# Graph convolutions, neighbour aggregation, masked graph attention, hop and framelet layers

A Trainium2 kernel in raw Bass, and a series of changes to it. Each change is traced through the code, then its result is given.

The kernel is written in raw engine programs: `block.sync` loads, PE, ACT, DVE and Pool each run their own stream, and semaphores with running counts are the only order between them. Products with the adjacency matrix run in eight chunks of 512 rows, with operands split into high and low f16 parts scaled by `SPLIT`. The attention layer walks 32 blocks of 128 queries with four heads each, and every `phase` of eight steps interleaves scores, exponentials, turned weights and weighted values of neighbouring heads over the eight PSUM banks. For the next block, PE turns `x` and forms the skip term and the queries in bank 7 or 6, from which DVE (`take_xr`) and ACT (`halve_queries`) read. `Count.link` makes DVE wait for its own last instruction, and `enter` and `leave` keep that count right across the `Fori` loop.

## The inputs

The reference program's inputs, by name, type and shape:

~~~text
x: float32 [4096, 128]
adj: float32 [4096, 4096]
L0_gnn_W1: float32 [128, 128]
L0_gnn_b1: float32 [128]
L0_gnn_W2: float32 [128, 128]
L0_gnn_b2: float32 [128]
L1_gnn_Wq: float32 [128, 128]
L1_gnn_bq: float32 [128]
L1_gnn_Wk: float32 [128, 128]
L1_gnn_bk: float32 [128]
L1_gnn_Wv: float32 [128, 128]
L1_gnn_bv: float32 [128]
L1_gnn_Ws: float32 [128, 128]
L1_gnn_bs: float32 [128]
L1_gnn_Wb: float32 [384, 1]
L2_gnn_W: float32 [128, 128]
L2_gnn_b: float32 [128]
L3_gnn_d_list: float32 [3, 4096]
L3_gnn_weight: float32 [128, 128]
L3_gnn_filt: float32 [3, 4096]
L3_gnn_bias: float32 [128]
~~~

## The kernel

This version passes the check below. Parts that the changes do not touch are left out, as marked.

~~~python
from contextlib import ExitStack
import concourse.bass as bass
from concourse import mybir
from concourse.alu_op_type import AluOpType as ALU
ds = bass.ds
N, F, P = 4096, 128, 128
NB = N // P
CH = 512
BPC = CH // P
NCH = N // CH
TQ = 4
TC = NB // TQ
K_NEAR = 4
HEADS, C = 4, 32
JD = 3
LN_EPS = 1e-5
SPLIT = 64.0
MASKED = -1e30
ATT_SCALE = 1.0 / float(C) ** 0.5
GRP = 1024
NG = N // GRP
EXP = 1024
STEPS = NB // 4
DVE_STEPS = [1, 4, 6]
ACT_STEPS = [t for t in range(STEPS) if t not in DVE_STEPS]
S_RING = 2
T_RING = 4
LAG = 3
K_AGG1, K_AGG2, K_HOP1, K_HOP2, K_FRM1, K_FRM2 = range(6)
class Count:
    def __init__(self, eng, sem):
        self.eng, self.sem, self.base, self.turn, self.n = eng, sem, 0, None, 0
    def link(self, ins):
        self.n += 1
        ins.then_inc(self.sem, 1)
        self.eng.wait_ge(self.sem, self.value())
    def value(self):
        if self.turn is None:
            return self.base + self.n
        i, first, per_turn = self.turn
        return i * per_turn + (self.base + self.n - first * per_turn)
    def enter(self, i, first, per_turn):
        self.base, self.n, self.turn = self.base + self.n, 0, (i, first, per_turn)
    def leave(self, turns):
        _, _, per_turn = self.turn
        assert self.n == per_turn, (self.n, per_turn)
        self.base, self.n, self.turn = self.base + turns * per_turn, 0, None
def graph_layers_kernel(nc, x, adj, W1, b1, W2, b2, Wq, bq, Wk, bk, Wv, bv, Ws, bs, Wb, Wh, bh,
                        d_list, Wf, filt, bf, out):
    f32, bf16, f16, u32 = mybir.dt.float32, mybir.dt.bfloat16, mybir.dt.float16, mybir.dt.uint32
    ACT = mybir.ActivationFunctionType
    X_AX = mybir.AxisListType.X
    adjT = nc.dram_tensor("adjT_tiles", (NCH * TQ * P, 2 * TC * CH), f16).ap()
    gtab = nc.dram_tensor("scaled_x_rows", (N, F), f32).ap()
    ctx = ExitStack()
    with ctx:
        def sb(name, shape, dt=f32):
            return ctx.enter_context(nc.sbuf_tensor(name, shape, dt))
        def sem(name):
            return ctx.enter_context(nc.semaphore(name))
        RES = TQ - 1
        xres = sb("xres", [P, NB * F])
        XA = sb("XA", [P, NB * F])
# ... lines 64 to 113 left out
        e_c, e_q = e_cq[:, 0:CH], e_cq[:, CH:2 * CH]
        e_sum = sb("e_sum", [P, BPC])
        e_var = sb("e_var", [P, BPC])
        e_std = sb("e_std", [P, BPC])
        oc = sb("oc", [P, 2, CH])
        xst = sb("xst", [P, 2, F])
        xTst = sb("xTst", [P, 2, P])
        q_full = sb("q_full", [P, 2, P])
        q_hi = sb("q_hi", [P, 2, P], f16)
# ... lines 123 to 132 left out
        cat_t = oc[:, 0, 0:3 * F]
        gate_z = sb("gate_z", [P, 1])
        gate_e = sb("gate_e", [P, 1])
        gate_b = sb("gate_b", [P, 1])
        att = sb("att", [P, F])
        xr_new = oc[:, 1, 0:F]
        o_sum = oc[:, 1, F:2 * F]
        st6 = sb("st6", [P, 6])
        mv = sb("mv", [P, 2])
        mv_all = sb("mv_all", [P, NB, 2])
        a_std = sb("a_std", [P, NB])
        a_rstd = sb("a_rstd", [P, NB])
        PS = ctx.enter_context(nc.psum_tensor("PS", [P, 8 * CH], f32))
        def bank(b):
            return PS[:, b * CH:(b + 1) * CH]
        R2h = R2[:, :].bitcast(f16)
        zT = [R2h[:, 0:N], R2h[:, N:2 * N]]
        scaled_x = R2[:, N:2 * N]
        XA16 = XA[:, :].bitcast(f16)
        XB16 = maskb[:, :, :].rearrange("p s n -> p (s n)").bitcast(f16)
        op_A = [XA16[:, 0:N], XA16[:, N:2 * N]]
# ... lines 154 to 159 left out
        V = XA
        W_1, W_2, W_H, W_F, W_Q, W_K, W_V, W_S = (w_sb[:, i, :] for i in range(8))
        B_1, B_2, B_H, B_F, B_V, B_S = (bias_sb[:, i, :] for i in range(6))
        weight_of = [W_1, W_2, W_H, W_H, W_F, ident[:, :]]
        operand_of = [op_A, op_A, op_A, op_B, op_A, op_B]
        def by_block(ap):
            return ap.rearrange("p (b f) -> p b f", f=F)
        def over_blocks(vec):
            return vec.unsqueeze(1).to_broadcast([P, BPC, F])
        def over_features(vec, n=BPC, f=F):
            return vec.unsqueeze(2).to_broadcast([P, n, f])
        consts_in = sem("consts_in")
        made = sem("made")
# ... lines 173 to 217 left out
        v_taken = sem("v_taken")
        k_ready = sem("k_ready")
        k_halved = sem("k_halved")
        k_stacked = sem("k_stacked")
        mask_rows_in = sem("mask_rows_in")
        mask_ready = sem("mask_ready")
        xst_ready = sem("xst_ready")
        xT_turned = sem("xT_turned")
        xT_copied = sem("xT_copied")
        xr_taken = sem("xr_taken")
        q_ready = sem("q_ready")
        q_halved = sem("q_halved")
        q_stacked = sem("q_stacked")
        s_ready = sem("s_ready")
        s_taken = sem("s_taken")
        max_ready = sem("max_ready")
        exp_done = sem("exp_done")
        pt_ready = sem("pt_ready")
        pt_by_act = sem("pt_by_act")
        pt_by_dve = sem("pt_by_dve")
        o_ready = sem("o_ready")
        o_copied = sem("o_copied")
        o_turned = sem("o_turned")
        gate_in = sem("gate_in")
        gate_exp = sem("gate_exp")
        avar_ready = sem("avar_ready")
        astd_ready = sem("astd_ready")
        att_done = sem("att_done")
        att_kept = sem("att_kept")
        passed = sem("passed")
        act_link = sem("act_link")
        dve_link = sem("dve_link")
        def loads_before(k, q):
            return NCH * k if k <= K_HOP1 or q >= RES else NCH * K_HOP1 + (NCH - 1) * (k - K_HOP1)
        def is_kept(k, q):
            return k >= K_HOP1 and q < RES
        N_CONSTS = 0
        consts = []
        consts.append((by_block(xres[:, :]), x.rearrange("(b p) f -> p b f", p=P)))
        for i, w in enumerate((W1, W2, Wh, Wf, Wq, Wk, Wv, Ws)):
            consts.append((w_sb[:, i, :], w))
# ... lines 259 to 266 left out
        N_CONSTS = 16 * len(consts)
        N_MADE = 14
        def apart(eng):
            eng.sem_inc(passed, 1)
        block = ctx.enter_context(nc.Block())
        @block.sync
        def _(sp):
# ... lines 274 to 276 left out
            def load_rows(j, q):
                src = adj[ds(j * CH, CH), q * TC * P:(q + 1) * TC * P]
                sp.dma_start(tiles[:, q % 2, :].rearrange("p (b m) -> p b m", b=BPC),
                             src.rearrange("(b p) m -> p b m", p=P)).then_inc(rows_in[q % 2], 16)
# ... lines 281 to 292 left out
            def load_tile(j, q):
                sp.dma_start(tiles16[:, q, :, :, :].rearrange("p a c n -> p (a c n)"),
                             adjT[ds((j * TQ + q) * P, P), :]).then_inc(tile_in[q], 16)
            def slot_free(k, j, q):
                if q < RES:
                    sp.wait_ge(tile_used[q], j + (loads_before(k, q) - (1 if is_kept(k, q) else 0)))
                else:
                    sp.wait_ge(y_ready, j + NCH * k)
            def load_rest(k):
                with sp.Fori(1, NCH) as j:
                    for q in range(TQ):
                        slot_free(k, j, q)
                        apart(sp)
                        load_tile(j, q)
# ... lines 307 to 324 left out
            def load_mask_rows(b):
                sp.dma_start(adj_rows[:, :], adj[ds(b * P, P), :]).then_inc(mask_rows_in, 16)
            sp.wait_ge(att_done, 1)
            load_mask_rows(0)
            with sp.Fori(1, NB) as b:
# ... lines 330 to 332 left out
            def keep_tile(q):
                sp.dma_start(kept[q].rearrange("p a c n -> p (a c n)"), adjT[q * P:(q + 1) * P, :])\
                    .then_inc(kept_in[q], 16)
# ... lines 336 to 348 left out
        def _(pool):
            pool.memset(ident[:, :], 0.0).then_inc(made, 1)
            pool.wait_ge(made, 1)
            pool.affine_select(out=ident[:, :], in_=ident[:, :], compare_op=ALU.not_equal, fill=1.0,
                               base=0, pattern=[[-1, P]], channel_multiplier=1).then_inc(made, 1)
            fills = [(eps_ln, LN_EPS), (zero1, 0.0), (neg_half, -0.5 * SPLIT ** 2), (ones3, 1.0)]
            fills += [(lo_q[C * r:C * (r + 1)], -1.0 if r >= 2 else 0.0) for r in range(4)]
            fills += [(lo_k[C * r:C * (r + 1)], -1.0 if r % 2 else 0.0) for r in range(4)]
            for n, (t, value) in enumerate(fills):
                pool.wait_ge(made, n + 2)
                pool.memset(t[:, :], value).then_inc(made, 1)
            pool.wait_ge(table_out, 16)
            def gather(b, s):
                pool.tensor_copy(idx_st[:, s, :], near_idx[:, ds(b * K_NEAR, K_NEAR)])\
                    .then_inc(idx_staged, 1)
                pool.wait_ge(idx_staged, b + 1)
                apart(pool)
                for n in range(K_NEAR):
                    pool.indirect_dma_start(
                        out=gat[:, s, n, :], out_offset=None, in_=gtab[:, :],
                        in_offset=bass.IndirectOffsetOnAxis(ap=idx_st[:, s, n:n + 1], axis=0),
                    ).then_inc(rows_gathered[s], 16)
            gather(0, 0)
            gather(1, 1)
            with pool.Fori(1, NB // 2) as i:
                for s in range(2):
                    b = i * 2 + s
                    pool.wait_ge(u_ready, b - 1)
                    pool.wait_ge(rows_gathered[s], i * (16 * K_NEAR))
                    gather(b, s)
            pool.wait_ge(k_stacked, NCH * HEADS)
            def stage_x(b, s):
                pool.tensor_copy(xst[:, s, :], xres[:, ds(b * F, F)]).then_inc(xst_ready, 1)
            def mask(b, s):
                pool.wait_ge(mask_rows_in, b * 16 + 16)
                apart(pool)
                pool.tensor_scalar(maskb[:, s, :], adj_rows[:, :], 0.0, MASKED, ALU.is_equal, ALU.mult)\
                    .then_inc(mask_ready, 1)
            for s in range(2):
                stage_x(s, s)
            mask(1, 1)
            with pool.Fori(1, NB // 2) as i:
                for s in range(2):
                    b = i * 2 + s
                    pool.wait_ge(xT_turned, b - 1)
                    stage_x(b, s)
                    pool.wait_ge(s_taken, (b - 1) * (HEADS * STEPS))
                    mask(b, s)
        @block.tensor
        def _(pe):
# ... lines 399 to 402 left out
            def turn_tile(j, q, first):
                pe.wait_ge(rows_in[q % 2], j * 32 + 16 * (q // 2 + 1))
                for c in range(TC):
                    if not first:
                        pe.wait_ge(bank_split, j * (TQ * TC) + ((q - 1) * TC + c + 1))
                    for b in range(BPC):
                        src = tiles[:, q % 2, (b * TC + c) * P:(b * TC + c + 1) * P]
                        ins = pe.transpose(PS[:, c * CH + b * P:c * CH + (b + 1) * P], src, ident[:, :])
                    ins.then_inc(bank_turned, 1)
            def turn_chunk(j, first):
                for q in range(TQ):
                    turn_tile(j, q, first and q == 0)
# ... lines 415 to 418 left out
            def product(k):
                X = operand_of[k]
# ... lines 421 to 444 left out
                def weigh(j, s, fresh=False):
                    if not fresh:
                        pe.wait_ge(e_taken, j + first_c)
                    pe.wait_ge(y_copied, j + (first_c + 1))
                    for b in range(BPC):
                        ins = pe.matmul(bank(2 + s)[:, b * P:(b + 1) * P], yT_sb[:, s, b * P:(b + 1) * P],
                                        weight_of[k], start=True, stop=True)
                    ins.then_inc(e_ready, 1)
                def turn_z(j, s):
                    pe.wait_ge(z_ready, j + 1)
                    for b in range(BPC):
                        ins = pe.transpose(bank(4 + s)[:, b * P:(b + 1) * P],
                                           zc[:, s, b * P:(b + 1) * P], ident[:, :])
                    ins.then_inc(zT_turned, 1)
                def sum_z(j, s):
                    pe.wait_ge(zT_ready, j + 1)
                    pe.matmul(PS[0:JD, 6 * CH:7 * CH], neg_half[:, :], sqz[:, s, :], start=True,
                              stop=True).then_inc(sq_ready, 1)
                def add_near(j, s):
                    pe.wait_ge(u_ready, j * BPC + BPC)
                    for b in range(BPC):
                        ins = pe.matmul(bank(s)[:, b * P:(b + 1) * P], near_u[:, s * BPC + b, :],
                                        ident[:, :], start=False, stop=(b == BPC - 1),
                                        skip_group_check=True)
                    ins.then_inc(y_ready, 1)
# ... lines 470 to 512 left out
            def kv_chunk(j, s, first):
# ... lines 514 to 519 left out
                if not first:
                    pe.wait_ge(v_taken, j - 1)
                for b in range(BPC):
                    ins = pe.matmul(bank(6 + s)[:, b * P:(b + 1) * P], yT_sb[:, s, b * P:(b + 1) * P],
                                    W_V, start=True, stop=True)
                ins.then_inc(v_ready, 1)
                for h in range(HEADS):
                    if not (first and s == 0):
                        pe.wait_ge(k_halved, j * HEADS + (h + 1 - HEADS))
                    pe.matmul(bank(h), wk4[:, h, :, :].rearrange("p r c -> p (r c)"), yT_sb[:, s, :],
                              start=True, stop=True).then_inc(k_ready, 1)
            pe.wait_ge(att_done, 1)
            kv_chunk(0, 0, True)
            kv_chunk(1, 1, True)
            with pe.Fori(1, NCH // 2) as i:
                kv_chunk(i * 2, 0, False)
                kv_chunk(i * 2 + 1, 1, False)
            pe.wait_ge(k_stacked, NCH * HEADS)
            pe.wait_ge(v_taken, NCH)
            def turn_x(b, s, m):
                pe.wait_ge(xst_ready, b + 1)
                pe.transpose(bank(m)[:, 0:P], xst[:, s, :], ident[:, :]).then_inc(xT_turned, 1)
            def queries(b, s, pr, m):
                if pr == 0:
                    pe.wait_ge(xT_copied, b + 1)
                    pe.matmul(bank(m)[:, 0:F], xTst[:, s, :], W_S, start=True, stop=True)
                else:
                    pe.wait_ge(q_halved, b * 2 + 1)
                for hh in range(2):
                    o = P + hh * P
                    ins = pe.matmul(bank(m)[:, o:o + P],
                                    wq4[:, 2 * pr + hh, :, :].rearrange("p r c -> p (r c)"),
                                    xTst[:, s, :], start=True, stop=True)
                ins.then_inc(q_ready, 1)
            def scores(v, qb, s, h, t, first):
                if t == 0 and h % 2 == 0:
                    pe.wait_ge(q_stacked, qb * 2 + (h // 2 + 1))
                if not (first and t < S_RING):
                    pe.wait_ge(s_taken, v * STEPS + (t - S_RING + 1))
                pe.matmul(bank(t % S_RING), qst[:, s, h, :], kst[:, h, t * CH:(t + 1) * CH],
                          start=True, stop=True).then_inc(s_ready, 1)
            def turn_weights(v, h, t):
                if t % (EXP // CH) == 0:
                    pe.wait_ge(exp_done, v * (N // EXP) + (t // (EXP // CH) + 1))
                for r in range(4):
                    col = (4 * t + r) * P
                    ins = pe.transpose(bank(S_RING + t % T_RING)[:, r * P:(r + 1) * P],
                                       att_w[h][:, col:col + P], ident[:, :])
                ins.then_inc(pt_ready, 1)
            def weigh_values(b, s, v, h, t, prev, prevprev):
                if t in ACT_STEPS:
                    pe.wait_ge(pt_by_act, v * len(ACT_STEPS) + (ACT_STEPS.index(t) + 1))
                else:
                    pe.wait_ge(pt_by_dve, v * len(DVE_STEPS) + (DVE_STEPS.index(t) + 1))
                if t == 0 and h == 0 and prev:
                    if prevprev:
                        pe.wait_ge(gate_in, b - 1)
# ... lines 577 to 587 left out
            def turn_out(b, m, asked):
                pe.wait_ge(o_copied, b + 1)
                if asked:
                    pe.wait_ge(q_halved, b * 2 + 6)
                for h in range(HEADS):
                    ins = pe.transpose(bank(m)[:, h * P:(h + 1) * P], oTs[:, h, :], ident[:, :])
                ins.then_inc(o_turned, 1)
            def phase(b, s, h, prev, prevprev, nxt):
                v = b * HEADS + h
                for t in range(STEPS):
                    if t >= LAG:
                        weigh_values(b, s, v, h, t - LAG, prev, prevprev)
                    elif h > 0:
                        weigh_values(b, s, v - 1, h - 1, STEPS + t - LAG, prev, prevprev)
                    elif prev:
                        weigh_values(b - 1, 1 - s, v - 1, HEADS - 1, STEPS + t - LAG, True, True)
                    turn_weights(v, h, t)
                    if h < 2 or nxt:
                        scores(v + 2, b if h < 2 else b + 1, s if h < 2 else 1 - s, (h + 2) % HEADS,
                               t, False)
                    if nxt and h == 0 and t == 5:
                        if prev:
                            pe.wait_ge(o_copied, b)
                        else:
                            pe.wait_ge(q_halved, 2)
                        turn_x(b + 1, 1 - s, 7 - s)
                    if nxt and h == 1 and t % 4 == 0:
                        queries(b + 1, 1 - s, t // 4, 7 - s)
                    if prev and h == 2 and t == 0:
                        turn_out(b - 1, 7 - s, nxt)
            turn_x(0, 0, 7)
            queries(0, 0, 0, 7)
            queries(0, 0, 1, 7)
            for v in range(2):
# ... lines 622 to 635 left out
            turn_out(NB - 1, 7, False)
            pe.wait_ge(att_done, NB + 1)
            for k in (K_HOP1, K_HOP2, K_FRM1, K_FRM2):
                product(k)
        @block.scalar
        def _(act):
            chain = Count(act, act_link)
            act.wait_ge(made, N_MADE)
            def store_tile(t, q):
                act.wait_ge(bank_split, t * TC + TC)
                act.dma_start(adjT[ds(t * P, P), :],
                              tiles16[:, 2 + q % 2, :, :, :].rearrange("p a c n -> p (a c n)"))\
                    .then_inc(adjT_out[q % 2], 16)
            def copy_tile(j, q, first, fresh):
                if not fresh:
                    act.wait_ge(adjT_out[q % 2], j * 32 + 16 * (q // 2))
                for c in range(TC):
                    act.wait_ge(bank_turned, j * (TQ * TC) + (q * TC + c + 1))
                    act.activation(tiles16[:, 2 + q % 2, 0, c, :], bank(c), ACT.Copy, scale=SPLIT)\
                        .then_inc(bank_copied, 1)
                    if c == TC // 2 and not first:
                        store_tile(j * TQ + (q - 1), q - 1)
# ... lines 658 to 663 left out
            act.wait_ge(deg_ready, 2)
            act.activation(deg[:, :], rowsum[:, :], ACT.Sqrt, bias=zero1[:, :]).then_inc(deg_root, 1)
            def product(k):
                first_c = NCH * k
                def chunk(j, s, n_ln, n_sw):
                    act.wait_ge(y_ready, j + (first_c + 1))
                    act.activation(yT_sb[:, s, :], bank(s), ACT.Copy, scale=1.0 / SPLIT ** 2)\
                        .then_inc(y_copied, 1)
                    if k == K_AGG1:
                        act.wait_ge(zT_turned, j + 1)
                        act.activation(zT[0][:, ds(j * CH, CH)], bank(4 + s), ACT.Copy, scale=SPLIT)\
                            .then_inc(act_link, 1)
                        act.activation(sqz[:, s, :], bank(4 + s), ACT.Square, bias=zero1[:, :])\
                            .then_inc(act_link, 1)
                        act.wait_ge(act_link, j * 2 + 2)
                        act.sem_inc(zT_ready, 1)
                    if k in (K_HOP1, K_HOP2):
                        act.wait_ge(swish_in, j + (n_sw + 1))
                        act.activation(e_exp[:, :], e_t[:, :], ACT.Exp, scale=-1.0, bias=zero1[:, :])\
                            .then_inc(swish_exp, 1)
                    if k in (K_AGG2, K_HOP2, K_FRM2):
                        act.wait_ge(var_ready, j + (n_ln + 1))
                        act.activation(e_std[:, :], e_var[:, :], ACT.Sqrt, scale=1.0 / F,
                                       bias=eps_ln[:, :]).then_inc(std_ready, 1)
                    if k == K_FRM2:
                        act.wait_ge(out_ready, j + 1)
                        act.dma_start(out[ds(j * CH, CH), :].rearrange("(b p) f -> p b f", p=P),
                                      by_block(oc[:, s, :])).then_inc(out_stored[s], 16)
                n_ln = {K_AGG2: 0, K_HOP2: NCH, K_FRM2: 2 * NCH}.get(k)
                n_sw = {K_HOP1: 0, K_HOP2: NCH}.get(k)
                with act.Fori(0, NCH // 2) as i:
                    for s in range(2):
                        chunk(i * 2 + s, s, n_ln, n_sw)
            product(K_AGG1)
            def keys(b, s, first):
                if not first:
                    act.wait_ge(near_found, b - 1)
                for g in range(NG):
                    act.wait_ge(keys_ready, b * NG + (g + 1))
                    act.activation(key_rows[s][:, g * GRP:(g + 1) * GRP], PS[:, g * GRP:(g + 1) * GRP],
                                   ACT.Copy).then_inc(keys_copied, 1)
# ... lines 705 to 711 left out
            act.wait_ge(d_near, 1)
            act.activation(near_t[:, :], near_s[:, :], ACT.Sqrt, bias=zero1[:, :]).then_inc(s_near, 1)
            act.wait_ge(s_near, 1)
            act.activation(near_s[:, :], near_t[:, :], ACT.Exp, scale=-0.5, bias=zero1[:, :])\
                .then_inc(s_near, 1)
            act.wait_ge(deg2_ready, 1)
            act.activation(deg[:, :], rdeg2[:, :], ACT.Sqrt, bias=zero1[:, :]).then_inc(deg2_root, 1)
            act.wait_ge(x_ready[K_AGG2], NCH)
            act.dma_start(gtab.rearrange("(b p) f -> p b f", p=P), by_block(scaled_x))\
                .then_inc(table_out, 16)
            product(K_AGG2)
            def kv_chunk(j, s, first):
# ... lines 724 to 727 left out
                for h in range(HEADS):
                    r = h % 2
                    act.wait_ge(k_ready, j * HEADS + (h + 1))
                    if not (first and s == 0 and h < 2):
                        act.wait_ge(k_stacked, j * HEADS + (h - 1))
                    act.activation(pts[r], bank(h), ACT.Identity, bias=bk4[:, h:h + 1],
                                   scale=SPLIT)\
                        .then_inc(act_link, 1)
                    act.activation(khi[:, r, :], bank(h), ACT.Identity, bias=bk4[:, h:h + 1],
                                   scale=SPLIT)\
                        .then_inc(k_halved, 1)
            khi = maskb[:, 0, 0:2 * CH].bitcast(f16).rearrange("p (r n) -> p r n", r=2)
            kv_chunk(0, 0, True)
            kv_chunk(1, 1, True)
            with act.Fori(1, NCH // 2) as i:
                kv_chunk(i * 2, 0, False)
                kv_chunk(i * 2 + 1, 1, False)
            def copy_xT(b, s, m):
                act.wait_ge(xT_turned, b + 1)
                act.activation(xTst[:, s, :], bank(m)[:, 0:P], ACT.Copy).then_inc(xT_copied, 1)
            def halve_queries(b, s, pr, m, first):
                act.wait_ge(q_ready, b * 2 + (pr + 1))
                if pr == 0:
                    act.wait_ge(xr_taken, b + 1)
                if not (first and pr == 0):
                    act.wait_ge(q_stacked, b * 2 + pr)
                for hh in range(2):
                    h = 2 * pr + hh
                    src = bank(m)[:, P + hh * P:P + (hh + 1) * P]
                    act.activation(q_full[:, hh, :], src, ACT.Identity, bias=bq4[:, h:h + 1],
                                   scale=SPLIT)\
                        .then_inc(act_link, 1)
                    ins = act.activation(q_hi[:, hh, :], src, ACT.Identity, bias=bq4[:, h:h + 1],
                                   scale=SPLIT)
                ins.then_inc(q_halved, 1)
            def exponentials(v, s, h, i):
                if i == 0:
                    act.wait_ge(max_ready, v + 1)
                w = att_w[h][:, i * EXP:(i + 1) * EXP]
                act.activation(w, w, ACT.Exp, bias=nbias[:, h:h + 1], scale=ATT_SCALE / SPLIT ** 2,
                               accum_out=den[:, s, h, i:i + 1]).then_inc(exp_done, 1)
            def copy_turned(v, t):
                act.wait_ge(pt_ready, v * STEPS + (t + 1))
                act.activation(pts[t % T_RING], bank(S_RING + t % T_RING), ACT.Copy).then_inc(pt_by_act, 1)
            def copy_out(b, m):
                act.wait_ge(o_ready, b + 1)
                act.activation(oTs[:, :, :].rearrange("p r n -> p (r n)"), bank(m), ACT.Copy)\
                    .then_inc(o_copied, 1)
            def gate(b):
                act.wait_ge(gate_in, b + 1)
                act.activation(gate_e[:, :], gate_z[:, :], ACT.Exp, scale=-1.0, bias=zero1[:, :])\
                    .then_inc(gate_exp, 1)
            def phase(b, s, h, prev, nxt):
                v = b * HEADS + h
                for t in range(STEPS):
                    if prev and h == 0 and t == LAG:
                        copy_out(b - 1, 7 - s)
                    if t in ACT_STEPS:
                        copy_turned(v, t)
                    if nxt and h == 0 and t == 6:
                        copy_xT(b + 1, 1 - s, 7 - s)
                    if nxt and h == 1 and t % 4 == 2:
                        halve_queries(b + 1, 1 - s, t // 4, 7 - s, False)
                    if prev and h == 3 and t == 0:
                        gate(b - 1)
                    if t % 2 == 1 and (h < HEADS - 1 or nxt):
                        exponentials(v + 1, s if h < HEADS - 1 else 1 - s, (h + 1) % HEADS, t // 2)
            copy_xT(0, 0, 7)
            halve_queries(0, 0, 0, 7, True)
            halve_queries(0, 0, 1, 7, True)
            for i in range(N // EXP):
                exponentials(0, 0, 0, i)
            for s in range(2):
                for h in range(HEADS):
                    phase(s, s, h, s > 0, True)
            with act.Fori(1, NB // 2 - 1) as i:
                for s in range(2):
                    for h in range(HEADS):
                        phase(i * 2 + s, s, h, True, True)
            for s in range(2):
                for h in range(HEADS):
                    phase(NB - 2 + s, s, h, True, s == 0)
            copy_out(NB - 1, 7)
            gate(NB - 1)
            act.wait_ge(avar_ready, NB)
            act.activation(a_std[:, :], mv_all[:, :, 1], ACT.Sqrt, bias=eps_ln[:, :]).then_inc(astd_ready, 1)
            for k in (K_HOP1, K_HOP2, K_FRM1, K_FRM2):
                product(k)
        @block.vector
        def _(dve):
            chain = Count(dve, dve_link)
            link = chain.link
            dve.wait_ge(consts_in, N_CONSTS)
            dve.wait_ge(made, N_MADE)
            link(dve.tensor_tensor(frm_t[:, :, :], frm[:, 0, :, :], frm[:, 1, :, :], ALU.mult))
# ... lines 823 to 825 left out
            for h in range(HEADS):
                for w4, w in ((wq4, W_Q), (wk4, W_K)):
                    link(dve.tensor_copy(w4[:, h, :, :], w[:, C * h:C * (h + 1)].unsqueeze(1)
                                         .to_broadcast([P, 4, C])))
            link(dve.tensor_scalar(bq4[:, :], bq4[:, :], SPLIT, None, ALU.mult))
# ... lines 831 to 833 left out
            def split_tile(j, q):
                for c in range(TC):
                    dve.wait_ge(bank_copied, j * (TQ * TC) + (q * TC + c + 1))
                    dve.scalar_tensor_tensor(tiles16[:, 2 + q % 2, 1, c, :], bank(c), SPLIT,
                                             tiles16[:, 2 + q % 2, 0, c, :], ALU.mult, ALU.subtract)\
                        .then_inc(bank_split, 1)
            def sum_rows(j, q):
                dve.wait_ge(rows_in[q % 2], j * 32 + 16 * (q // 2 + 1))
                dve.tensor_reduce(rs_part[:, q, ds(j * BPC, BPC)],
                                  tiles[:, q % 2, :].rearrange("p (b m) -> p b m", b=BPC),
                                  X_AX, ALU.add).then_inc(rows_summed, 1)
# ... lines 845 to 853 left out
            def split(k, j, src):
                hi, lo = (part[:, ds(j * CH, CH)] for part in operand_of[k])
                link(dve.tensor_scalar(hi, src, SPLIT, None, ALU.mult))
                dve.scalar_tensor_tensor(lo, src, SPLIT, hi, ALU.mult, ALU.subtract).then_inc(x_ready[k], 1)
                dve.wait_ge(x_ready[k], j + 1)
            def scale_x(k, r):
                for j in range(NCH):
                    g = scaled_x[:, j * CH:(j + 1) * CH]
                    link(dve.tensor_tensor(by_block(g), by_block(xres[:, j * CH:(j + 1) * CH]),
                                           over_features(r[:, j * BPC:(j + 1) * BPC]), ALU.mult))
                    split(k, j, g)
            scale_x(K_AGG1, rdeg)
            def layernorm(j, s, k, count):
                link(dve.tensor_reduce(e_sum[:, :], by_block(e_t[:, :]), X_AX, ALU.add))
                link(dve.tensor_scalar(e_sum[:, :], e_sum[:, :], 1.0 / F, None, ALU.mult))
                link(dve.tensor_tensor(by_block(e_c[:, :]), by_block(e_t[:, :]),
                                       over_features(e_sum[:, :]), ALU.subtract))
                link(dve.tensor_tensor(e_q[:, :], e_c[:, :], e_c[:, :], ALU.mult))
                dve.tensor_reduce(e_var[:, :], by_block(e_q[:, :]), X_AX, ALU.add).then_inc(var_ready, 1)
                dve.wait_ge(std_ready, count)
                link(dve.reciprocal(e_std[:, :], e_std[:, :]))
# ... lines 875 to 1009 left out
            def stage_chunk(j, s):
                dve.tensor_copy(oc[:, s, :], xres[:, ds(j * CH, CH)]).then_inc(kx_staged, 1)
            def kv_chunk(j, s, nxt):
                if nxt:
# ... lines 1014 to 1030 left out
            def take_scores(v, s, h, t):
                dve.wait_ge(s_ready, v * STEPS + (t + 1))
                apart(dve)
                dve.tensor_tensor_reduce(
                    out=att_w[h][:, t * CH:(t + 1) * CH], in0=bank(t % S_RING),
                    in1=maskb[:, s, t * CH:(t + 1) * CH], scale=1.0, scalar=-3.0e38, op0=ALU.add,
                    op1=ALU.max, accum_out=mx_part[:, t:t + 1]).then_inc(s_taken, 1)
                if t == STEPS - 1:
                    dve.wait_ge(s_taken, v * STEPS + (t + 1))
                    link(dve.tensor_reduce(mx4[:, s, h:h + 1], mx_part[:, :], X_AX, ALU.max))
                    dve.tensor_scalar(nbias[:, h:h + 1], mx4[:, s, h:h + 1], -ATT_SCALE / SPLIT ** 2, None,
                                      ALU.mult).then_inc(max_ready, 1)
            def stack_queries(b, s, pr):
                dve.wait_ge(q_halved, b * 2 + (pr + 1))
                dve.scalar_tensor_tensor(qst[:, s, 2 * pr:2 * pr + 2, :], q_hi[:, :, :], lo_q[:, :],
                                         q_full[:, :, :], ALU.mult, ALU.add).then_inc(q_stacked, 1)
            def take_xr(b, m):
                dve.wait_ge(q_ready, b * 2 + 1)
                dve.tensor_tensor(xr_new[:, :], bank(m)[:, 0:F], B_S, ALU.add).then_inc(xr_taken, 1)
            def keep_xr(b, s):
                dve.wait_ge(xr_taken, b + 1)
                link(dve.tensor_copy(cat[:, s, F:2 * F], xr_new[:, :]))
            def copy_turned(v, t):
                dve.wait_ge(pt_ready, v * STEPS + (t + 1))
                dve.tensor_copy(pts[t % T_RING], bank(S_RING + t % T_RING)).then_inc(pt_by_dve, 1)
            def weigh_heads(b, s, part):
                if part == 0:
                    dve.wait_ge(exp_done, b * (HEADS * N // EXP) + (HEADS * N // EXP))
                    link(dve.tensor_reduce(den4[:, :], den[:, s, :, :], X_AX, ALU.add))
                elif part == 1:
                    link(dve.reciprocal(rden4[:, :], den4[:, :]))
                else:
                    link(dve.scalar_tensor_tensor(rden4[:, :], mx4[:, s, :], MASKED / 10, rden4[:, :],
                                                  ALU.is_gt, ALU.mult))
            def normalise(b, s, m, part):
                if part == 0:
                    dve.wait_ge(o_turned, b + 1)
                    link(dve.tensor_reduce(o_sum[:, :].rearrange("p (h c) -> p h c", h=HEADS),
                                           bank(m).rearrange("p (h r c) -> p h c r", h=HEADS, r=4),
                                           X_AX, ALU.add))
                elif part == 1:
                    link(dve.tensor_tensor(cat[:, s, 0:F].rearrange("p (c h) -> p h c", h=HEADS),
                                           o_sum[:, :].rearrange("p (h c) -> p h c", h=HEADS),
                                           over_features(rden4[:, :], HEADS, C), ALU.mult))
                elif part == 2:
                    link(dve.tensor_tensor(cat[:, s, 2 * F:3 * F], cat[:, s, 0:F], cat[:, s, F:2 * F],
                                           ALU.subtract))
                else:
                    link(dve.tensor_tensor_reduce(out=cat_t[:, :], in0=cat[:, s, :], in1=wb_sb[:, :],
                                                  scale=1.0, scalar=0.0, op0=ALU.mult, op1=ALU.add,
                                                  accum_out=gate_z[:, :]))
                    dve.sem_inc(gate_in, 1)
            def blend(b, s, part):
                if part == 0:
                    dve.wait_ge(gate_exp, b + 1)
                    link(dve.tensor_scalar(gate_b[:, :], gate_e[:, :], -1.0, -1.0, ALU.mult, ALU.add))
                elif part == 1:
                    link(dve.reciprocal(gate_b[:, :], gate_b[:, :]))
                elif part == 2:
                    link(dve.scalar_tensor_tensor(att[:, :], cat[:, s, 2 * F:3 * F], gate_b[:, :],
                                                  cat[:, s, 0:F], ALU.mult, ALU.add))
                elif part == 3:
                    link(dve.tensor_tensor(att[:, :], att[:, :], xres[:, ds(b * F, F)], ALU.add))
                elif part == 4:
                    link(dve.bn_stats(st6[:, :], att[:, :]))
                elif part == 5:
                    dve.tensor_copy(xres[:, ds(b * F, F)], att[:, :]).then_inc(att_kept, 1)
                    apart(dve)
                    link(dve.bn_aggr(mv[:, :], st6[:, :]))
                else:
                    dve.wait_ge(att_kept, b + 1)
                    dve.tensor_copy(mv_all[:, ds(b, 1), :], mv[:, :].unsqueeze(1)).then_inc(avar_ready, 1)
            def finish():
                dve.wait_ge(avar_ready, NB)
                dve.wait_ge(astd_ready, 1)
                link(dve.reciprocal(a_rstd[:, :], a_std[:, :]))
                for b in range(NB):
                    dve.tensor_scalar(xres[:, b * F:(b + 1) * F], xres[:, b * F:(b + 1) * F],
                                      mv_all[:, b, 0:1], a_rstd[:, b:b + 1],
                                      ALU.subtract, ALU.mult).then_inc(att_done, 1)
            def phase(b, s, h, prev, nxt):
                v = b * HEADS + h
                for t in range(STEPS):
                    if t in DVE_STEPS:
                        copy_turned(v, t)
                    if h < 2 or nxt:
                        if h == 2 and t == 0:
                            dve.wait_ge(mask_ready, b + 2)
                        take_scores(v + 2, s if h < 2 else 1 - s, (h + 2) % HEADS, t)
                    if h == 0 and prev and t < 3:
                        weigh_heads(b - 1, 1 - s, t)
                    if h == 1 and nxt:
                        if t == 1:
                            take_xr(b + 1, 7 - s)
                        if t in (4, 7):
                            stack_queries(b + 1, 1 - s, t // 5)
                    if h == 2 and prev and 2 <= t < 6:
                        normalise(b - 1, 1 - s, 7 - s, t - 2)
                    if h == 3 and prev:
                        if 1 <= t:
                            blend(b - 1, 1 - s, t - 1)
                    if h == 3 and nxt and t == 6:
                        keep_xr(b + 1, 1 - s)
            dve.wait_ge(mask_rows_in, 16)
            dve.tensor_scalar(maskb[:, 0, :], adj_rows[:, :], 0.0, MASKED, ALU.is_equal, ALU.mult)\
                .then_inc(mask_ready, 1)
            take_xr(0, 7)
            stack_queries(0, 0, 0)
            stack_queries(0, 0, 1)
            keep_xr(0, 0)
            dve.wait_ge(mask_ready, 1)
            for v in range(2):
                for t in range(STEPS):
                    take_scores(v, 0, v, t)
            for s in range(2):
                for h in range(HEADS):
                    phase(s, s, h, s > 0, True)
            with dve.Fori(1, NB // 2 - 1) as i:
                chain.enter(i, 1, 2 * (4 + 3 + 4 + 6 + 1))
                for s in range(2):
                    for h in range(HEADS):
                        phase(i * 2 + s, s, h, True, True)
            chain.leave(NB // 2 - 2)
            for s in range(2):
                for h in range(HEADS):
                    phase(NB - 2 + s, s, h, True, s == 0)
            for part in range(3):
                weigh_heads(NB - 1, 1, part)
            for part in range(4):
                normalise(NB - 1, 1, 7, part)
            for part in range(7):
                blend(NB - 1, 1, part)
            finish()
            for j in range(NCH):
                dve.wait_ge(att_done, (j + 1) * BPC + 1)
                split(K_HOP1, j, xres[:, j * CH:(j + 1) * CH])
            for k in (K_HOP1, K_HOP2, K_FRM1, K_FRM2):
                product(k)
_INS = ['x', 'adj', 'L0_gnn_W1', 'L0_gnn_b1', 'L0_gnn_W2', 'L0_gnn_b2', 'L1_gnn_Wq', 'L1_gnn_bq',
        'L1_gnn_Wk', 'L1_gnn_bk', 'L1_gnn_Wv', 'L1_gnn_bv', 'L1_gnn_Ws', 'L1_gnn_bs', 'L1_gnn_Wb',
        'L2_gnn_W', 'L2_gnn_b', 'L3_gnn_d_list', 'L3_gnn_weight', 'L3_gnn_filt', 'L3_gnn_bias']
_OUTS = [((4096, 128), 'float32')]
def kernel(**inputs):
    import numpy as _np
# ... lines 1175 to 1179 left out
    for name in _INS:
        a = _np.ascontiguousarray(inputs[name])
        arrays[f"in_{name}_dram"] = a
        args.append(nc.dram_tensor(f"in_{name}_dram", a.shape, _mybir.dt.from_np(a.dtype), kind="ExternalInput").ap())
    for i, (shape, dtype) in enumerate(_OUTS):
        dt = _mybir.dt.from_np(_np.dtype(dtype))
        args.append(nc.dram_tensor(f"out_{i}_dram", shape, dt, kind="ExternalOutput").ap())
# ... lines 1187 to 1191 left out
~~~

## The check

Each version is built for the chip and then run in the instruction-level simulator with its race detector on. The run must end, and the outputs must be finite and agree with the reference within bounds. A version can fail by a data race (a PSUM bank conflict among them), a semaphore race, a deadlock, NaN or inf, wrong values, a read of memory that it has not written, or a refusal by the build. The simulator fills memory that was never written with NaN and refuses most reads of bytes that still belong to an earlier tile.

## Change 1, to the kernel above

~~~diff
--- before.py
+++ after.py
@@ -139,9 +139,8 @@
         o_sum = oc[:, 1, F:2 * F]
         st6 = sb("st6", [P, 6])
         mv = sb("mv", [P, 2])
-        mv_all = sb("mv_all", [P, NB, 2])
-        a_std = sb("a_std", [P, NB])
-        a_rstd = sb("a_rstd", [P, NB])
+        a_std = sb("a_std", [P, 1])
+        a_rstd = sb("a_rstd", [P, 1])
         PS = ctx.enter_context(nc.psum_tensor("PS", [P, 8 * CH], f32))
         def bank(b):
             return PS[:, b * CH:(b + 1) * CH]
@@ -243,7 +242,6 @@
         avar_ready = sem("avar_ready")
         astd_ready = sem("astd_ready")
         att_done = sem("att_done")
-        att_kept = sem("att_kept")
         passed = sem("passed")
         act_link = sem("act_link")
         dve_link = sem("dve_link")
@@ -609,6 +607,7 @@
                         if prev:
                             pe.wait_ge(o_copied, b)
                         else:
+                            pe.wait_ge(xr_taken, 1)
                             pe.wait_ge(q_halved, 2)
                         turn_x(b + 1, 1 - s, 7 - s)
                     if nxt and h == 1 and t % 4 == 0:
@@ -777,6 +776,9 @@
                 act.wait_ge(gate_in, b + 1)
                 act.activation(gate_e[:, :], gate_z[:, :], ACT.Exp, scale=-1.0, bias=zero1[:, :])\
                     .then_inc(gate_exp, 1)
+            def root(b):
+                act.wait_ge(avar_ready, b + 1)
+                act.activation(a_std[:, :], mv[:, 1:2], ACT.Sqrt, bias=eps_ln[:, :]).then_inc(astd_ready, 1)
             def phase(b, s, h, prev, nxt):
                 v = b * HEADS + h
                 for t in range(STEPS):
@@ -790,6 +792,8 @@
                         halve_queries(b + 1, 1 - s, t // 4, 7 - s, False)
                     if prev and h == 3 and t == 0:
                         gate(b - 1)
+                    if prev and h == 3 and t == 6:
+                        root(b - 1)
                     if t % 2 == 1 and (h < HEADS - 1 or nxt):
                         exponentials(v + 1, s if h < HEADS - 1 else 1 - s, (h + 1) % HEADS, t // 2)
             copy_xT(0, 0, 7)
@@ -809,8 +813,7 @@
                     phase(NB - 2 + s, s, h, True, s == 0)
             copy_out(NB - 1, 7)
             gate(NB - 1)
-            act.wait_ge(avar_ready, NB)
-            act.activation(a_std[:, :], mv_all[:, :, 1], ACT.Sqrt, bias=eps_ln[:, :]).then_inc(astd_ready, 1)
+            root(NB - 1)
             for k in (K_HOP1, K_HOP2, K_FRM1, K_FRM2):
                 product(k)
         @block.vector
@@ -1093,20 +1096,16 @@
                     link(dve.tensor_tensor(att[:, :], att[:, :], xres[:, ds(b * F, F)], ALU.add))
                 elif part == 4:
                     link(dve.bn_stats(st6[:, :], att[:, :]))
-                elif part == 5:
-                    dve.tensor_copy(xres[:, ds(b * F, F)], att[:, :]).then_inc(att_kept, 1)
+                else:
                     apart(dve)
                     link(dve.bn_aggr(mv[:, :], st6[:, :]))
+                    dve.sem_inc(avar_ready, 1)
+            def finish(b, part):
+                if part == 0:
+                    dve.wait_ge(astd_ready, b + 1)
+                    link(dve.reciprocal(a_rstd[:, :], a_std[:, :]))
                 else:
-                    dve.wait_ge(att_kept, b + 1)
-                    dve.tensor_copy(mv_all[:, ds(b, 1), :], mv[:, :].unsqueeze(1)).then_inc(avar_ready, 1)
-            def finish():
-                dve.wait_ge(avar_ready, NB)
-                dve.wait_ge(astd_ready, 1)
-                link(dve.reciprocal(a_rstd[:, :], a_std[:, :]))
-                for b in range(NB):
-                    dve.tensor_scalar(xres[:, b * F:(b + 1) * F], xres[:, b * F:(b + 1) * F],
-                                      mv_all[:, b, 0:1], a_rstd[:, b:b + 1],
+                    dve.tensor_scalar(xres[:, ds(b * F, F)], att[:, :], mv[:, 0:1], a_rstd[:, :],
                                       ALU.subtract, ALU.mult).then_inc(att_done, 1)
             def phase(b, s, h, prev, nxt):
                 v = b * HEADS + h
@@ -1127,10 +1126,13 @@
                     if h == 2 and prev and 2 <= t < 6:
                         normalise(b - 1, 1 - s, 7 - s, t - 2)
                     if h == 3 and prev:
-                        if 1 <= t:
+                        if 1 <= t < 7:
                             blend(b - 1, 1 - s, t - 1)
                     if h == 3 and nxt and t == 6:
                         keep_xr(b + 1, 1 - s)
+                    if h == 3 and prev and t == 7:
+                        finish(b - 1, 0)
+                        finish(b - 1, 1)
             dve.wait_ge(mask_rows_in, 16)
             dve.tensor_scalar(maskb[:, 0, :], adj_rows[:, :], 0.0, MASKED, ALU.is_equal, ALU.mult)\
                 .then_inc(mask_ready, 1)
@@ -1146,7 +1148,7 @@
                 for h in range(HEADS):
                     phase(s, s, h, s > 0, True)
             with dve.Fori(1, NB // 2 - 1) as i:
-                chain.enter(i, 1, 2 * (4 + 3 + 4 + 6 + 1))
+                chain.enter(i, 1, 2 * (4 + 3 + 4 + 6 + 1 + 1))
                 for s in range(2):
                     for h in range(HEADS):
                         phase(i * 2 + s, s, h, True, True)
@@ -1158,11 +1160,12 @@
                 weigh_heads(NB - 1, 1, part)
             for part in range(4):
                 normalise(NB - 1, 1, 7, part)
-            for part in range(7):
+            for part in range(6):
                 blend(NB - 1, 1, part)
-            finish()
+            for part in range(2):
+                finish(NB - 1, part)
+            dve.wait_ge(att_done, NB + 1)
             for j in range(NCH):
-                dve.wait_ge(att_done, (j + 1) * BPC + 1)
                 split(K_HOP1, j, xres[:, j * CH:(j + 1) * CH])
             for k in (K_HOP1, K_HOP2, K_FRM1, K_FRM2):
                 product(k)
~~~

The final normalisation of the attention layer moves from one pass after all blocks into each block's `phase`, with single-column `a_std` and `a_rstd`, and the tensor engine gains a wait on `xr_taken`. Two things are to be checked: whether the `avar_ready`/`astd_ready` exchange can always complete and protects `mv` and `a_std` between blocks, and whether the `chain.enter` total equals the links issued per turn.

In the `h == 3` phase DVE issues `blend` parts 0 to 5 at `t` = 1 to 6; part 5 links `bn_aggr` into `mv`, then runs `dve.sem_inc(avar_ready, 1)`. ACT's `root(b - 1)` stands at `t == 6`, and DVE asks for `astd_ready` only at `t == 7`. Up to `t` = 6 DVE needs `gate_exp` from ACT's `t == 0` and PE's turned weights and scores; for these ACT issued the exponentials one phase earlier, and the copies that `weigh_values` asks for by its own `t == 3`. No circle forms.

The next `bn_aggr` into `mv` follows the wait in `finish`, which needs the increment carried by the `Sqrt` that read `mv`. The next `Sqrt` into `a_std` needs an `avar_ready` raised after the linked `reciprocal` has read `a_std`. Both columns are protected.

Links per block are 4 in `take_scores`, 3 in `weigh_heads`, 4 in `normalise`, 6 in `blend`, 1 in `keep_xr` and 1 in `finish`: 19. Part 1 of `finish` increments `att_done` instead. Two blocks give 38, which equals `2 * (4 + 3 + 4 + 6 + 1 + 1)`, so the assertion in `leave` holds.

Verdict: it passes the check.

Result: the version passed the check.

## Change 2, on top of change 1

~~~diff
--- before.py
+++ after.py
@@ -242,6 +242,7 @@
         avar_ready = sem("avar_ready")
         astd_ready = sem("astd_ready")
         att_done = sem("att_done")
+        att_kept = sem("att_kept")
         passed = sem("passed")
         act_link = sem("act_link")
         dve_link = sem("dve_link")
@@ -607,7 +608,6 @@
                         if prev:
                             pe.wait_ge(o_copied, b)
                         else:
-                            pe.wait_ge(xr_taken, 1)
                             pe.wait_ge(q_halved, 2)
                         turn_x(b + 1, 1 - s, 7 - s)
                     if nxt and h == 1 and t % 4 == 0:
~~~

The change removes the tensor engine's `xr_taken` wait before the first in-phase `turn_x` and declares a semaphore `att_kept`. Two things are to be checked: whether `q_halved` reaching 2 implies that `take_xr(0, 7)` has read `bank(7)` before `turn_x` overwrites it, and whether `att_kept`, declared with no increment or wait, leaves the build and the other semaphores sound.

With `b` = 0 and `s` = 0, `pe.wait_ge(q_halved, 2)` stands before `turn_x(1, 1, 7)`, which writes the columns of `bank(7)` that `take_xr(0, 7)` reads. ACT's `halve_queries(0, 0, 0, 7, True)` executes `act.wait_ge(xr_taken, b + 1)`, a wait for 1, before its four activations. `xr_taken` is raised by the `tensor_tensor` of `take_xr` itself, hence on its completion. The first `q_halved` increment sits on the last of those four activations, the second on the last of `halve_queries(0, 0, 1, 7, True)`. The Trainium skill's PSUM page calls ScalarE's queue strict FIFO, so a count of 2 covers all eight ACT reads of bank 7 in the two `halve_queries` calls and the DVE read before them. The removed wait was implied.

`att_kept = sem("att_kept")` enters one more semaphore context. The printed kernel declares the same name in the same position, so the number of semaphores is again the one that kernel uses. Every `then_inc` and `wait_ge` names its own handle, so the extra handle moves no count and holds no instruction back.

Verdict: it passes the check.

Result: the version passed the check.

## Change 3, on top of change 1

~~~diff
--- before.py
+++ after.py
@@ -223,6 +223,7 @@
         xst_ready = sem("xst_ready")
         xT_turned = sem("xT_turned")
         xT_copied = sem("xT_copied")
+        xr_ready = sem("xr_ready")
         xr_taken = sem("xr_taken")
         q_ready = sem("q_ready")
         q_halved = sem("q_halved")
@@ -379,7 +380,6 @@
                 pool.tensor_copy(xst[:, s, :], xres[:, ds(b * F, F)]).then_inc(xst_ready, 1)
             def mask(b, s):
                 pool.wait_ge(mask_rows_in, b * 16 + 16)
-                apart(pool)
                 pool.tensor_scalar(maskb[:, s, :], adj_rows[:, :], 0.0, MASKED, ALU.is_equal, ALU.mult)\
                     .then_inc(mask_ready, 1)
             for s in range(2):
@@ -540,8 +540,10 @@
             def queries(b, s, pr, m):
                 if pr == 0:
                     pe.wait_ge(xT_copied, b + 1)
-                    pe.matmul(bank(m)[:, 0:F], xTst[:, s, :], W_S, start=True, stop=True)
+                    pe.matmul(bank(m)[:, 0:F], xTst[:, s, :], W_S, start=True,
+                              stop=True).then_inc(xr_ready, 1)
                 else:
+                    pe.wait_ge(xr_taken, b + 1)
                     pe.wait_ge(q_halved, b * 2 + 1)
                 for hh in range(2):
                     o = P + hh * P
@@ -746,8 +748,6 @@
                 act.activation(xTst[:, s, :], bank(m)[:, 0:P], ACT.Copy).then_inc(xT_copied, 1)
             def halve_queries(b, s, pr, m, first):
                 act.wait_ge(q_ready, b * 2 + (pr + 1))
-                if pr == 0:
-                    act.wait_ge(xr_taken, b + 1)
                 if not (first and pr == 0):
                     act.wait_ge(q_stacked, b * 2 + pr)
                 for hh in range(2):
@@ -1048,7 +1048,7 @@
                 dve.scalar_tensor_tensor(qst[:, s, 2 * pr:2 * pr + 2, :], q_hi[:, :, :], lo_q[:, :],
                                          q_full[:, :, :], ALU.mult, ALU.add).then_inc(q_stacked, 1)
             def take_xr(b, m):
-                dve.wait_ge(q_ready, b * 2 + 1)
+                dve.wait_ge(xr_ready, b + 1)
                 dve.tensor_tensor(xr_new[:, :], bank(m)[:, 0:F], B_S, ALU.add).then_inc(xr_taken, 1)
             def keep_xr(b, s):
                 dve.wait_ge(xr_taken, b + 1)
@@ -1136,8 +1136,8 @@
             dve.wait_ge(mask_rows_in, 16)
             dve.tensor_scalar(maskb[:, 0, :], adj_rows[:, :], 0.0, MASKED, ALU.is_equal, ALU.mult)\
                 .then_inc(mask_ready, 1)
+            stack_queries(0, 0, 0)
             take_xr(0, 7)
-            stack_queries(0, 0, 0)
             stack_queries(0, 0, 1)
             keep_xr(0, 0)
             dve.wait_ge(mask_ready, 1)
~~~

The change signals `take_xr` through a new `xr_ready`, moves the `xr_taken` wait from `halve_queries` to `queries`, runs the first `stack_queries` before `take_xr`, and drops `apart(pool)` from `mask`. Two things are to be checked: whether `take_xr`'s read of `bank(m)` is ordered against every conflicting PE and ACT access to that bank, and whether `mask` without `apart(pool)` still honours its preceding waits.

`take_xr` waits for `xr_ready` and reads columns 0 to 127 of `bank(m)`; `halve_queries` reads columns 128 to 383 and now waits only for `q_ready` and `q_stacked`. In block 0, `stack_queries(0, 0, 0)` comes first and needs `q_halved` 1, so ACT's first pair is over before `take_xr(0, 7)`.

For block 1, inside `phase(0, 0, 1, ...)`, PE issues `queries(1, 1, 0, 7)` at `t` = 0, and DVE's `copy_turned` and `take_scores` at `t` = 1 wait for later PE work, so PE is ordered. ACT's `halve_queries(1, 1, 0, 7, False)` at `t` = 2 needs `q_ready` 3 and `q_stacked` 2, the latter given in block 0. ACT's `max_ready` wait at `t` = 1 reaches back to DVE's previous phase only, and its `pt_ready` waits reach PE steps that need no DVE work of this phase. Nothing places it after `take_xr(1, 7)`. The Trainium skill's PSUM page counts two engines' reads of one bank and quadrant as a collision, disjoint columns included.

In `mask`, the waits on `s_taken` and `mask_rows_in` still precede `tensor_scalar`, as two waits precede `tensor_copy` in `gather`'s loop. Bank 7 is the fault.

Verdict: it fails with a data race.

Result: the version failed with a data race.

~~~text
PsumBankConflict: PSUM bank conflict (core 0): Activation READ(PS) and the earlier DVE READ(PS) both use PSUM bank 7, partitions 0-31, and nothing orders them: the earlier instruction is DVE instruction #915 and engine Activation is only synchronized with DVE instructions through #909. Two engines may not access one 2048-byte PSUM bank within the same 32-partition quadrant at the same time, reads included and whether or not their bytes overlap (here partitions 0-127 on DVE and 0-127 on Activation): the bank is one single-ported RAM per partition and the hardware does not arbitrate. On trn2 the NEFF runs to completion and NRT reports TRAINIUM_NC_ERROR_TYPE_PSUM_COLLISION (NRT_EXEC_COMPLETED_WITH_ERR, code 1004), a colliding read can return corrupted data and a colliding Activation or DVE write is mostly dropped; measured for every pairing of a PE write, an Activation read or write and a DVE read or write in one block, clean across quadrants and across banks. Order the two with a semaphore wait, or put them on different banks. (neuron-cc's scheduler fences such pairs, in a pass concourse does not run; Tile serializes the accesses to each PSUM bank.)
[cut]
~~~

## Change 4, on top of change 2

~~~diff
--- before.py
+++ after.py
@@ -223,6 +223,7 @@
         xst_ready = sem("xst_ready")
         xT_turned = sem("xT_turned")
         xT_copied = sem("xT_copied")
+        xr_ready = sem("xr_ready")
         xr_taken = sem("xr_taken")
         q_ready = sem("q_ready")
         q_halved = sem("q_halved")
@@ -242,7 +243,6 @@
         avar_ready = sem("avar_ready")
         astd_ready = sem("astd_ready")
         att_done = sem("att_done")
-        att_kept = sem("att_kept")
         passed = sem("passed")
         act_link = sem("act_link")
         dve_link = sem("dve_link")
@@ -541,8 +541,10 @@
             def queries(b, s, pr, m):
                 if pr == 0:
                     pe.wait_ge(xT_copied, b + 1)
-                    pe.matmul(bank(m)[:, 0:F], xTst[:, s, :], W_S, start=True, stop=True)
+                    pe.matmul(bank(m)[:, 0:F], xTst[:, s, :], W_S, start=True,
+                              stop=True).then_inc(xr_ready, 1)
                 else:
+                    pe.wait_ge(xr_taken, b + 1)
                     pe.wait_ge(q_halved, b * 2 + 1)
                 for hh in range(2):
                     o = P + hh * P
@@ -1048,7 +1050,7 @@
                 dve.scalar_tensor_tensor(qst[:, s, 2 * pr:2 * pr + 2, :], q_hi[:, :, :], lo_q[:, :],
                                          q_full[:, :, :], ALU.mult, ALU.add).then_inc(q_stacked, 1)
             def take_xr(b, m):
-                dve.wait_ge(q_ready, b * 2 + 1)
+                dve.wait_ge(xr_ready, b + 1)
                 dve.tensor_tensor(xr_new[:, :], bank(m)[:, 0:F], B_S, ALU.add).then_inc(xr_taken, 1)
             def keep_xr(b, s):
                 dve.wait_ge(xr_taken, b + 1)
~~~

The change lets `take_xr` start on a new `xr_ready`, raised by the `W_S` matmul, adds an `xr_taken` wait to the second half of `queries`, and deletes `att_kept`. Two things are to be checked: whether `take_xr`'s read of `bank(m)` is safe beside the query matmuls that follow into that bank, and whether the `xr_taken` wait in `queries` can always be met given the engines' program orders.

In `queries` with `pr == 0` the `W_S` matmul carries `.then_inc(xr_ready, 1)`, and the two matmuls of `for hh in range(2)` follow with no wait between. They write columns 128 to 383 of the same `bank(m)` on the same 128 partitions, and only the last one raises `q_ready`. `take_xr(0, 7)` now waits for `xr_ready` 1, so it is released after the first of three matmuls. Ahead of it DVE has the `mask_rows_in` wait and the masking `tensor_scalar`, neither tied to the query matmuls. DVE therefore reads bank 7 with PE's query writes into it unordered. The Trainium skill's PSUM page forbids this per bank and 32-partition quadrant, whatever the columns, and the chip does not arbitrate.

The `xr_taken` wait stands at `pr == 1`, after PE has issued the matmul that raises `xr_ready`. On DVE `take_xr(0, 7)` precedes both `stack_queries`; in a phase it stands at `t == 1` and needs PE work up to that step, while PE asks at `t` = 4. That wait can be met, so the break is the collision in block 0.

Verdict: it fails with a data race.

Result: the version failed with a data race.

~~~text
PsumBankConflict: PSUM bank conflict (core 0): DVE READ(PS) and the earlier PE WRITE(PS) both use PSUM bank 7, partitions 0-31, and nothing orders them: the earlier instruction is PE instruction #3821 and engine DVE is only synchronized with PE instructions through #3819. Two engines may not access one 2048-byte PSUM bank within the same 32-partition quadrant at the same time, reads included and whether or not their bytes overlap (here partitions 0-127 on PE and 0-127 on DVE): the bank is one single-ported RAM per partition and the hardware does not arbitrate. On trn2 the NEFF runs to completion and NRT reports TRAINIUM_NC_ERROR_TYPE_PSUM_COLLISION (NRT_EXEC_COMPLETED_WITH_ERR, code 1004), a colliding read can return corrupted data and a colliding Activation or DVE write is mostly dropped; measured for every pairing of a PE write, an Activation read or write and a DVE read or write in one block, clean across quadrants and across banks. Order the two with a semaphore wait, or put them on different banks. (neuron-cc's scheduler fences such pairs, in a pass concourse does not run; Tile serializes the accesses to each PSUM bank.)
[cut]
~~~
